# A change to a kernel

A Trainium2 kernel in raw Bass. Each change is traced through the code before it is run; then its result is given, and at the end why.

## The inputs

From the reference program:

~~~python
kernel_name = 'mk_adaln_d2_jaxref_r8_7cf5be'
~~~

The reference program's inputs, by name, type and shape:

~~~text
L0_attn_x: float32 [16, 256, 128]
L0_attn_w_q: float32 [128, 128]
L0_attn_w_k: float32 [128, 32]
L0_attn_w_v: float32 [128, 32]
L0_attn_w_o: float32 [128, 128]
L0_attn_norm_w: float32 [128]
L0_ffn_gate_w: float32 [128, 8]
L0_ffn_bias: float32 [8]
L0_ffn_up_w: float32 [8, 128, 512]
L0_ffn_up_b: float32 [8, 512]
L0_ffn_down_w: float32 [8, 512, 128]
L0_ffn_down_b: float32 [8, 128]
L0_ffn_sw_up: float32 [128, 512]
L0_ffn_sb_up: float32 [512]
L0_ffn_sw_down: float32 [512, 128]
L0_ffn_sb_down: float32 [128]
L0_c: float32 [16, 128]
L0_wmod: float32 [128, 768]
L1_attn_w_ln_z: float32 [128, 128]
L1_attn_b_ln_z: float32 [128]
L1_attn_w_dt: float32 [128, 128]
L1_attn_b_dt: float32 [128]
L1_attn_w_y: float32 [128, 128]
L1_attn_b_y: float32 [128]
L1_attn_w_yact: float32 [128, 128]
L1_attn_b_yact: float32 [128]
L1_attn_h0: float32 [128]
L1_attn_w_fc: float32 [512, 128]
L1_attn_b_fc: float32 [512]
L1_attn_w_fcact: float32 [512, 128]
L1_attn_b_fcact: float32 [512]
L1_attn_w_out: float32 [128, 512]
L1_attn_b_out: float32 [128]
L1_attn_g_sio: float32 [128]
L1_attn_g_ffn: float32 [128]
L1_ffn_W_r: float32 [128, 128]
L1_ffn_W_k: float32 [128, 128]
L1_ffn_W_v: float32 [128, 128]
L1_ffn_mu_r: float32 [128]
L1_ffn_mu_k: float32 [128]
L1_c: float32 [16, 128]
L1_wmod: float32 [128, 768]
~~~

## The kernel

This version passes the check below. Parts that the changes do not touch are left out, as marked.

~~~python
from contextlib import ExitStack
import numpy as np
import concourse.bass as bass
from concourse import mybir
F = mybir.dt.float32
R = mybir.dt.float32r
B16 = mybir.dt.bfloat16
ALU = mybir.AluOpType
ACT = mybir.ActivationFunctionType
AX = mybir.AxisListType
NB, S, D = 16, 256, 128
T = NB * S
CH = 512
NCH = T // CH
# ... lines 15 to 21 stand in the diff
S_CEN = 144 + 2 * NT
NSEL = S_CEN + 128
def constants():
    c = np.zeros((128, NCONST), np.float32)
    c[:, C_ID:C_ID + 128] = np.eye(128)
    c[:, C_MEAN:C_MEAN + 128] = 1.0 / 128
    i = np.arange(8)
    theta = np.power(np.float32(10000.0), (np.float32(-2.0) * (i // 2).astype(np.float32) / np.float32(8)))
    ang = np.arange(S, dtype=np.float32)[:, None] * theta[None, :].astype(np.float32)
    rf = np.cos(ang) + np.sin(ang) * np.where(np.arange(S) % 2 == 0, -1.0, 1.0)[:, None].astype(np.float32)
    for j in range(4):
        for k in range(3):
            c[32 * j + 8 * k:32 * j + 8 * k + 8, C_RF:C_RF + S] = rf.T
        c[32 * j + 16:32 * j + 24, C_QM] = -1.0
        c[32 * j + 8:32 * j + 16, C_KM] = -1.0
        c[32 * j:32 * j + 32, C_BM + j] = 1.0
        c[32 * j + 24:32 * j + 26, C_ON + j] = 1.0
    c[:, C_L:C_L + 64] = (np.arange(8)[None, :] < np.arange(8)[:, None]).reshape(1, 64)
    c[:, C_EPS + 0] = 1e-5
    c[:, C_EPS + 1] = 1.1920929e-07
    c[:, C_EPS + 2] = 1e-6
    sel = np.zeros((128, NSEL), np.float32)
    sel[:, S_UT:S_UT + 128] = (np.arange(128)[:, None] < np.arange(128)[None, :]) / 128.0
    sel[:, S_KE:S_KE + 8] = CAP * np.arange(8)
    sel[:, S_TH:S_TH + 8] = CH * np.arange(8)
    sel[:, S_IT:S_IT + NT] = np.arange(NT)
    sel[:, S_RT:S_RT + NT] = CH * np.arange(NT)
    sel[:, S_CEN:S_CEN + 128] = np.eye(128) - 1.0 / 128
    m = np.zeros((128, 128 + 512 + 512), np.float32)
    m[:, 0:128] = np.eye(128)
    q = np.arange(128)
    m[:, 128:640] = np.tile(np.where(q[None, :] > q[:, None], NEG, 0.0), (1, 4))
# ... lines 54 to 59 stand in the diff
    "rms_var": ("PE", 0.86, None), "rms_rs": ("ACT", 0.7, "rsqrt"), "rms_norm": ("DVE", 0.8, None), "zd": ("PE", 1.72, None), "rec": ("ACT", 2.1, "sigmoid"),
    "scan": ("DVE", 2.2, None), "yam": ("PE", 0.86, None), "ya": ("ACT", 0.7, "silu"), "ym": ("PE", 0.86, None),
    "y": ("DVE", 0.8, None), "hy": ("POOL", 1.45, None), "fam": ("PE", 0.86, None), "fm": ("PE", 0.86, None),
    "fa": ("ACT", 0.7, "silu"), "f": ("DVE", 0.8, None), "mom": ("PE", 0.86, None), "mo": ("DVE", 2.6, None),
    "mix0": ("POOL", 1.9, None), "mix1": ("DVE", 2.1, None), "km": ("PE", 0.86, None), "rm": ("PE", 0.86, None),
    "kact": ("ACT", 1.3, None), "ract": ("ACT", 0.7, "sigmoid"), "v1m": ("PE", 0.86, None), "mix5": ("DVE", 1.0, None),
    "ux": ("POOL", 1.4, None), "om": ("PE", 0.46, None), "yo": ("ACT", 0.6, None), "store": ("SP", 0.1, None),
}
HOP, SWITCH = 0.15, 1.3
class Ring:
    def __init__(self, ids, ends=None):
        self.ids, self.n = list(ids), 0
        self.ends = dict(ends or {})
    def take(self, end):
        k = self.ids[self.n % len(self.ids)]
        self.n += 1
# ... lines 76 to 84 stand in the diff
        self.steps, self.count, self.nth, self.slot, self.prior = [], {}, {}, {}, {}
    def put(self, stage, *key):
        self.count[stage] = self.nth[(stage, *key)] = self.count.get(stage, 0) + 1
        self.steps.append((stage, *key))
    def take(self, ring, what, *key, end):
        self.slot[(what, *key)], self.prior[(what, *key)] = ring.take(end)
def pipeline(gens, depth):
    gens, live = list(gens), []
    while gens or live:
        if gens and len(live) < depth:
            live.append(gens.pop(0))
        for g in list(live):
            if next(g, 1) == 1:
                live.remove(g)
def arrange(P, jobs, done):
    free, table, live = {}, None, []
    for rank, job in jobs:
        live.append([rank, job, 0.0, next(job)])
    while live:
        best = None
        for x in live:
            _, _, ready, (stage, key, takes, after) = x
            engine, held, wants = HELD[stage]
            if any((s, *k) not in done for s, *k in after):
                continue
            start = max([ready, free.get(engine, 0.0)] + [done[(s, *k)] + HOP for s, *k in after])
            gone = False
            for n, (ring, *_) in enumerate(takes):
                k, when = ring.free(done)
                if k is None or sum(r is ring for r, *_ in takes) > 1 and n and len(ring.ids) < 2:
                    gone = True
                    break
                start = max(start, when + HOP)
            if gone:
                continue
            switch = SWITCH if wants and table != wants else 0.0
            score = start + switch
            if best is None or score < best[0]:
                best = (score, x, start + switch + held)
        assert best, [x[3][0:2] for x in live]
        _, x, end = best
        stage, key, takes, _ = x[3]
        engine, held, wants = HELD[stage]
        for ring, what, wkey, ends in takes:
            k, _ = ring.free(done)
            P.slot[(what, *wkey)], P.prior[(what, *wkey)] = k, ring.ends.get(k, ())
            ring.ends[k] = (ends,)
        P.put(stage, *key)
        done[(stage, *key)] = free[engine] = end
        if stage == "gather":
            done[(stage, *key)] = end = end + 2.5
        table = wants or table
        x[2] = end + HOP
        x[3] = next(x[1], None)
        if x[3] is None:
            live.remove(x)
def weave(pairs):
    live = [[g, k, 0] for g, k in pairs]
    total = max(k for _, k, _ in live)
    for i in range(total):
        for x in live:
            while x[0] is not None and x[2] * total <= i * x[1]:
                x[2] += 1
                if next(x[0], 1) == 1:
                    x[0] = None
    for x in live:
        if x[0] is not None:
            for _ in x[0]:
                pass
SIGNALS = {
# ... lines 155 to 165 left out
    "rw_tp": "rows", "rw": "rows", "xt_tp": "xt", "xs": "xt", "up": "up", "gelu": "up", "down": "down", "ev": "ev",
    "cmb": "cmb", "fin": "fin1", "fin_bk": "fin2", "moe_x": "fin3", "cen": "lc",
# ... lines 168 to 170 left out
    "fa_mm": "fam", "fa": "fa", "f_mm": "fm", "hf": "f", "mo_mm": "mom", "mo": "mo", "l1_x": "mo",
# ... lines 172 to 174 left out
def schedule():
    P = Plan()
    put, take = P.put, P.take
    R0 = Ring(range(8))
    XC, SQ, RS_ = Ring(range(6)), Ring(range(4)), Ring(range(4))
# ... lines 180 to 194 left out
    def layernorm(c, s, ring, hold=True):
        take(ring, "ln_mean", c, s, end=("xc", c, s))
        take(XC, "xc", c, s, end=("h", c, s))
        put("ln_mean", c, s)
        yield
        take(SQ, "sq", c, s, end=("var", c, s))
# ... lines 201 to 206 left out
        take(RS_, "rs", c, s, end=("normed", c, s))
# ... lines 208 to 214 left out
    def rmsnorm(c, s, ring, hold=True):
        take(SQ, "rsq", c, s, end=("rvar", c, s))
# ... lines 217 to 222 left out
        take(RS_, "rrs", c, s, end=("xn", c, s))
# ... lines 224 to 233 left out
    pipeline([modulation()] + [first(c) for c in range(NCH)], NCH + 1)
    put("wq")
    XC, SQ, RS_ = (Ring(range(n), {k: r.ends[k] for k in range(n)}) for r, n in ((XC, 4), (SQ, 2), (RS_, 2)))
    RR = Ring([0, 1, 6], R0.ends)
    RV = Ring([7], R0.ends)
    RE = Ring([0, 1], {n: R0.ends[2 + 2 * n] + R0.ends[3 + 2 * n] for n in range(2)})
    LDT = Ring(range(2))
# ... lines 241 to 321 left out
    def stage1(b):
        if b < NB:
            if b == 0:
                projs[0] = project(0)
            if b % 2 == 0:
                yield from projs.pop(b // 2)
            put("spread", b)
            yield
            yield from maxima(b)
            if b % 2 and b + 1 < NB:
                projs[(b + 1) // 2] = p = project((b + 1) // 2)
                for _ in range(3):
                    next(p)
                    yield
    for _ in stage1(0):
        pass
    for b in range(NB + 1):
        weave([(stage1(b + 1), 20), (combine(b - 1) if b > 0 else iter(()), 8), (attend(b) if b < NB else iter(()), 6),
               (norm_route(b), 13)])
    ends = {**R0.ends, **{k: RR.ends[k] for k in (0, 1, 6)}, 7: RV.ends[7]}
    for n in range(2):
# ... lines 343 to 349 stand in the diff
        yield from dispatch(NCH - 1, RX)
        put("plan_tiles")
        yield
        put("plan_bias")
        for t in range(NF):
            put("fetch", t)
        yield
        put("plan_rows")
        yield
    def turn_weights():
        for n in range(6):
            take(RX, "tw", n, end=("tw_hi", n))
            put("tw", n)
            yield
            yield
    side = last_chunk()
    blocks = [(*u, k) for u in units for k in range(4)]
# ... lines 367 to 373 stand in the diff
            take(RU, "up", kind, u, k, end=("gelu", kind, u, k))
            take(GF, "gf", kind, u, k, end=("down", kind, u, k))
            put("up", kind, u, k)
            if kind == "s" and k == 1:
# ... lines 378 to 385 stand in the diff
        if n >= LAG:
            kind, u, k = blocks[n - LAG]
            if k == 0:
                take(RD, "down", kind, u, end=("ev", kind, u))
            put("down", kind, u, k)
            if k == 3:
                put("ev", kind, u)
                if kind == "t":
                    put("store_rows", u)
# ... lines 395 to 404 stand in the diff
        yield stage("lc", c, s, takes=[(BK, "lc", (c, s), ("normed", c, s))])
        yield stage("ln_sq", c, s, takes=[(SQ, "sq", (c, s), ("var", c, s))])
        yield stage("ln_var", c, s, takes=[(BK, "ln_var", (c, s), ("rs", c, s))])
        yield stage("ln_rs", c, s, takes=[(RS_, "rs", (c, s), ("normed", c, s))])
        yield stage("ln_norm", c, s, takes=[(XC, "xc", (c, s), ("h", c, s))])
        yield stage("ln_mod", c, s)
    def rmsnorm1(c, s):
        yield stage("rms_sq", c, s, takes=[(SQ, "rsq", (c, s), ("rvar", c, s))])
        yield stage("rms_var", c, s, takes=[(BK, "rms_var", (c, s), ("rrs", c, s))])
# ... lines 414 to 421 stand in the diff
        yield from layernorm1(c, "a1")
        yield from rmsnorm1(c, "g")
        yield stage("zd", c, takes=[(BK, "z", (c,), ("z", c)), (BK, "d", (c,), ("A", c))])
        yield stage("rec", c, takes=[(SZ, "sz", (c,), ("Bz", c)), (SD, "sd", (c,), ("Bz", c)), (AA, "A", (c,), ("hs", c))])
        yield stage("scan", c, takes=[(BZ, "Bz", (c,), ("y_mm", c))])
        yield stage("ym", c, takes=[(BK, "y_bk", (c,), ("y", c))])
        yield stage("y", c, takes=[(SD, "y", (c,), ("hy", c))], after=[("ya", c)])
        yield stage("hy", c)
        yield from rmsnorm1(c, "h")
    def gate1(c):
        yield stage("yam", c, takes=[(BK, "ya_bk", (c,), ("ya", c))], after=[("rms_norm", c, "g")])
# ... lines 433 to 439 stand in the diff
                    after=[("mom", c, k - 1)] if k else [])
    def channel(c):
        yield stage("mo", c, after=[("mom", c, 3)])
        yield from layernorm1(c, "f1")
        yield stage("mix0", c, takes=[(SZ, "mr", (c,), ("r_mm", c)), (SD, "mk", (c,), ("k_mm", c))])
        yield stage("mix1", c)
        yield stage("km", c, takes=[(BK, "k_bk", (c,), ("k_act", c))])
        yield stage("kact", c, takes=[(KK, "kk", (c,), ("v1_mm", c))])
        yield stage("v1m", c, takes=[(BK, "v1", (c,), ("u", c))])
        yield stage("mix5", c, takes=[(UT, "ut", (c,), ("o_tp", c))], after=[("ract", c)])
        yield stage("ux", c)
        yield stage("om", c, takes=[(BK, "o_bk", (c,), ("yo", c))])
        yield stage("yo", c, takes=[(YO, "yo", (c,), ("yo", c))])
        yield stage("store", c)
# ... lines 454 to 461 stand in the diff
    def __init__(self, eng):
        self.eng, self.seen = eng, {}
    def wait_ge(self, sem, value):
        if self.seen.get(id(sem), 0) < value:
            self.eng.wait_ge(sem, value)
            self.seen[id(sem)] = value
def build(nc, i, out):
    ctx = ExitStack()
    with ctx:
        program(nc, i, out, ctx)
ROWS = [("L0_attn_norm_w", 1), ("L0_ffn_down_b", 8), ("L0_ffn_sb_down", 1), ("L0_ffn_up_b", 32),
        ("L0_ffn_sb_up", 4), ("L1_attn_b_ln_z", 1), ("L1_attn_b_dt", 1), ("L1_attn_b_y", 1),
        ("L1_attn_b_yact", 1), ("L1_attn_h0", 1), ("L1_attn_b_fc", 4), ("L1_attn_b_fcact", 4),
        ("L1_attn_b_out", 1), ("L1_attn_g_sio", 1), ("L1_attn_g_ffn", 1), ("L1_ffn_mu_r", 1),
        ("L1_ffn_mu_k", 1)]
PLACE, NROW = {}, 0
for _name, _k in ROWS:
    PLACE[_name] = NROW
    NROW += _k
TURN = ((0, 2), (2, 4), (6, 1), (7, 4), (11, 4), (15, 4))
NAMES = ["L1_attn_w_ln_z", "L1_attn_w_dt", "L1_attn_w_y", "L1_attn_w_yact", "L1_ffn_W_r", "L1_ffn_W_k", "L1_ffn_W_v"]
def program(nc, i, out, ctx):
    P = schedule()
    slot, prior = P.slot, P.prior
    sems = {n: ctx.enter_context(nc.semaphore("s_" + n)) for n in SIGNALS}
    def at(signal, *key):
        return sems[signal], P.nth[(SIGNALS[signal], *key)]
    def sem(name):
        return ctx.enter_context(nc.semaphore(name))
    ld_const, ld_c, ld_self, ld_wqkv, ld_masks, ld_wo, ld_gate, ld_rows_act = (
        sem("ld_" + n) for n in ("const", "c", "self", "wqkv", "masks", "wo", "gate", "rows_act"))
    ld_rows_pool = sem("ld_rows_pool")
# ... lines 494 to 500 stand in the diff
    XD = nc.dram_tensor("expert_rows", (E * CAP, D), F, kind="Internal").ap()
    YD = nc.dram_tensor("expert_out", (NT * CH, D), F, kind="Internal").ap()
    part, moe = ExitStack(), ExitStack()
    def sb(name, shape, dt=F, where=None):
        return (where or ctx).enter_context(nc.sbuf_tensor(name, shape, dt))
    PS = ctx.enter_context(nc.psum_tensor("PS", [128, 4096], F))
    def bank(*use):
        k = slot[use]
        return PS[:, 512 * k:512 * k + 512]
    X = sb("X", [128, T])
    H = sb("H", [128, NB, S + 2])
    XN = sb("XN", [128, T])
    CT = sb("CT", [128, NCONST])
    ident = CT[:, C_ID:C_ID + 128]
    mean = CT[:, C_MEAN:C_MEAN + 128]
    SEL = sb("SEL", [128, NSEL])
    upper, ebase, steps512 = SEL[:, S_UT:S_UT + 128], SEL[:, S_KE:S_KE + 8], SEL[:, S_TH:S_TH + 8]
    centre, tile_no, tile_row = SEL[:, S_CEN:S_CEN + 128], SEL[:, S_IT:S_IT + NT], SEL[:, S_RT:S_RT + NT]
    five = sb("five", [128, 5 * CH])
    ZT, SU, SDN, HT0, HT1 = five_ = [five[:, CH * k:CH * k + CH] for k in range(5)]
    SDN = SDN.rearrange("p (k h) -> p k h", k=4)
    HT = [a.rearrange("p (k d) -> p k d", k=4) for a in (HT0, HT1)]
    MASK, SL, MS = sb("MASK", [128, NCH, 4, 8]), sb("SL", [128, NCH, 4, 8]), sb("MS", [128, 4, 8])
    WS = sb("WS", [128, NCH, 4, 9])
    IU, IG = sb("IU", [128, NCH, 2, 4], mybir.dt.uint32), sb("IG", [128, 2, NCH * 4], mybir.dt.uint32)
    W01 = sb("W01", [128, 2, NCH * 4])
    RUN, m1, s1 = sb("RUN", [128, NCH, 8]), sb("m1", [128, 4]), sb("s1", [128, 4])
# ... lines 528 to 535 left out
    keep = [[sb(f"{n}{k}", [128, CH]) for k in range(m)] for n, m in (("xc", 4), ("sq", 2), ("rs", 2))]
    PT0 = [sb(f"PA{k}", [128, 4, 4, S], where=part) for k in range(2)]
    xin = PT0[1][:, :, :, :].rearrange("p a b n -> p (a b n)").rearrange("p (a k d) -> p a k d", a=NCH, k=4)
# ... lines 539 to 553 left out
    ldt = [sb(f"qt{k}", [128, CH], where=part) for k in range(2)]
    ldh = [sb(f"qr{k}", [128, CH], R, where=part) for k in range(2)]
    QS = [sb(f"QS{k}", [128, 4, CH], R, where=part) for k in range(2)]
    QM = [sb(f"QM{k}", [128, 4, S], R, where=part) for k in range(2)]
    KZ = [sb(f"KZ{k}", [128, 4, S], R, where=part) for k in range(2)]
    KS = sb("KS", [128, CH], R, where=part)
    MX = [sb(f"MX{k}", [128, 2, 4, 4], where=part) for k in range(2)]
    MH = [sb(f"MH{k}", [128, 2, 4, 4], R, where=part) for k in range(2)]
    MP = sb("MP", [128, 2, 4, 4, 32], where=part)
    PT1 = [sb(f"PB{k}", [128, 4, 4, 128], where=part) for k in range(2)]
    OT = sb("OT", [128, 4, S], where=part)
    pre_b = PT1[1][:, :, :, :].rearrange("p j g n -> p (j g n)")
    pre_o = OT[:, :, :].rearrange("p g n -> p (g n)")
    scr_pre = [a + b for a, b in zip(keep, ([pre_b[:, CH * k:CH * k + CH] for k in (0, 1)], [pre_b[:, CH * k:CH * k + CH] for k in (2, 3)],
                                            [pre_o[:, CH * k:CH * k + CH] for k in (0, 1)]))]
    SN = [sb(f"SN{k}", [128, 128], where=part) for k in range(2)]
    RC = [sb(f"RC{k}", [128, 16], where=part) for k in range(2)]
    ST = sb("ST", [128, S], where=part)
    rf2 = CT[:, C_RF:C_RF + S].unsqueeze(1).to_broadcast([128, 2, S])
    SCALE = 1.0 / float(np.sqrt(np.float32(8)))
    part.close()
    outn = [sb(f"on{k}", [128, 4, 128]) for k in range(2)]
    WL = sb("WL", [128, 19, 128])
# ... lines 577 to 590 stand in the diff
    LE, OH, PL = sb("LE", [128, NT, 9], where=moe), sb("OH", [128, NT, 8], where=moe), sb("PL", [128, NT, 8], where=moe)
    pt = [sb(f"pt{k}", [128, NT], where=moe) for k in range(2)]
    UP = sb("UP", [128, NT, 4, 8], where=moe)
    UB = sb("UB", [128, NT, 4], where=moe)
    R3 = [sb(f"R3_{k}", [128, NCH * 4, 8], where=moe) for k in range(2)]
# ... lines 596 to 605 stand in the diff
    od = out.rearrange("b s d -> (b s) d").rearrange("(c k p) d -> c p k d", k=4, p=128)
    def scratch(s):
        return {"a0": scr_pre, "q": scr_pre, "f0": keep}.get(s, scr_l1 if s in ("h", "f1") else None)
    def xc_of(c, s):
        return (scratch(s) or scr_l1)[0][slot["xc", c, s]][:, :]
    def sq_of(what, c, s):
        return (scratch(s) or scr_l1)[1][slot[what, c, s]][:, :]
    def rs_of(what, c, s):
        return (scratch(s) or scr_l1)[2][slot[what, c, s]][:, :]
    def col(n):
        return CT[:, n:n + 1]
    def vec(name, k=0):
        return V[:, PLACE[name] + k:PLACE[name] + k + 1]
    def mod(l, k, b):
        return MOD[:, l, k, b:b + 1]
    def hc(c):
        return H[:, 2 * c:2 * c + 2, 1:S + 1]
    def hb(b):
        return H[:, b, 1:S + 1]
    def two(ap):
        return ap.rearrange("p (a n) -> p a n", a=2)
    def chunk(a, c):
        return a[:, CH * c:CH * c + CH]
    def shared(c):
        return chunk(XN, c).rearrange("p (k d) -> p k d", k=4)
    def prologue_done():
        return at("xn", NCH - 1, "q")
    def x_ready(c, s):
        return {"a0": ("x_in", c), "f0": ("att_x", 2 * c + 1), "a1": ("moe_x", c), "f1": ("l1_x", c)}[s]
# ... lines 635 to 640 stand in the diff
            w.wait_ge(*at("silu", l))
            w.wait_ge(ld_const, 16)
            for e in prior["silu_t", l]:
                w.wait_ge(*at(*e))
            pe.transpose(bank("silu_t", l)[:, 0:16], sg[:, l, 1, :], ident[0:16, 0:16]).then_inc(sems["silu_tp"], 1)
        def modmm(l):
            w.wait_ge(*at("silu_T", l))
            w.wait_ge(ld_wmod[l], 16)
            for e in prior["modmm", l]:
                w.wait_ge(*at(*e))
            for k in range(6):
                m = pe.matmul(bank("modmm", l)[:, 16 * k:16 * k + 16], wmod[:, l, 128 * k:128 * k + 128], scT[:, l, :],
                              start=True, stop=True)
            m.then_inc(sems["mod_mm"], 1)
        def vecs():
            w.wait_ge(ld_rows_act, 16 * len(ROWS[::3]))
            w.wait_ge(ld_rows_pool, 16 * (len(ROWS) - len(ROWS[::3])))
# ... lines 658 to 809 left out
        def rows(c):
            w.wait_ge(*at("wst", c))
            w.wait_ge(zeroed, 5)
            for e in prior["rows", c]:
                w.wait_ge(*at(*e))
            for k in range(4):
                m = pe.transpose(bank("rows", c)[0:9, 128 * k:128 * k + 128], WS[:, c, k, :], ident)
            m.then_inc(sems["rw_tp"], 1)
        def xt(t):
            w.wait_ge(ld_t[t % NF], 48 * (t // NF + 1))
            for e in prior["xt", t]:
                w.wait_ge(*at(*e))
            for k in range(4):
                m = pe.transpose(bank("xt", t)[:, 128 * k:128 * k + 128], XT[t % NF][:, k, :], ident)
            m.then_inc(sems["xt_tp"], 1)
        def up(kind, u, k):
            bk, f = bank("up", kind, u, k), slice(128 * k, 128 * k + 128)
            for e in prior["up", kind, u, k]:
                w.wait_ge(*at(*e))
            if kind == "s":
                w.wait_ge(*at("h", u, "f0"))
                w.wait_ge(ld_shared, 64)
                pe.matmul(two(bk), SU[:, f], hc(u), start=True, stop=True).then_inc(sems["up"], 1)
            else:
                w.wait_ge(*at("xs", u))
                pe.matmul(bk, WU[u % NF][:, f], XS[slot["xs", u]][:, :], start=True, stop=True).then_inc(sems["up"], 1)
        def down(kind, u, k):
            bk, g = bank("down", kind, u), GF[slot["gf", kind, u, k]]
            wd = SDN if kind == "s" else WD[u % NF]
            w.wait_ge(*at("gelu", kind, u, k))
            for e in prior["down", kind, u]:
                w.wait_ge(*at(*e))
            for t in range(4):
                b = slice(128 * t, 128 * t + 128)
                m = pe.matmul(bk[:, b], g[:, b], wd[:, k, :], start=(k == 0 and t == 0),
                              stop=(k == 3 and t == 3 and kind == "t"))
            if kind == "s" and k == 3:
                w.wait_ge(*at("rw", u))
                for t in range(4):
                    b = slice(128 * t, 128 * t + 128)
                    m = pe.matmul(bk[:, b], WT[slot["wts", u]][:, b], DB[:, :], start=False, stop=(t == 3))
            m.then_inc(sems["down"], 1)
# ... lines 852 to 858 left out
        def tw(n):
# ... lines 860 to 862 left out
            for k in range(kn):
                w.wait_ge(ld_w1, 16 * (sum(m for _, m in TURN[:3]) + 3))
# ... lines 865 to 899 left out
        def mom(c, k):
            w.wait_ge(*at("hf", c, k))
# ... lines 902 to 904 left out
            pe.matmul(bank("mo", c), WL[:, 15 + k, :], hf[slot["hf", c, k]][:, :], start=(k == 0), stop=(k == 3)
# ... lines 906 to 931 left out
        do = {"silu_t": silu_t, "modmm": modmm, "vecs": vecs, "load": load, "ln_mean": ln_mean, "ln_var": ln_var,
              "rms_var": rms_var, "pj": pj, "pj_v": pj_v, "mx": mx, "qm": qm, "at": attend, "pv": pv, "nrm": nrm, "st": st,
              "wo": wo_, "rt_mm": rt_mm, "ht": ht, "dp": dp, "rows": rows, "xt": xt, "up": up, "down": down, "fin2": fin2, "tw": tw,
              "lc": lc, "zd": zd, "yam": yam, "ym": ym, "fam": fam, "fm": fm, "mom": mom, "km": km, "rm": rm, "v1m": v1m, "om": om}
        for stage, *key in P.steps:
            if stage in do:
                do[stage](*key)
    def vector(dve):
        w = Waits(dve)
        done = [0]
        def own(ins):
            done[0] += 1
            ins.then_inc(own_dve, 1)
            return own_dve, done[0]
# ... lines 946 to 955 left out
        def modmm(l):
# ... lines 957 to 963 left out
            for n, k in enumerate((2, 5)):
# ... lines 965 to 1083 left out
        def rt_tie(c):
            gt, ge = GT[:, :, :, :], GE[:, :, :, :]
            low = CT[:, C_L:C_L + 64].rearrange("p (a b) -> p a b", a=8).unsqueeze(1).to_broadcast([128, 4, 8, 8])
            w.wait_ge(own_dve, done[0])
# ... lines 1088 to 1090 left out
        def rt_rank(c):
            w.wait_ge(own_dve, done[0])
# ... lines 1093 to 1097 left out
        def rt_sum(c):
            w.wait_ge(own_dve, done[0])
# ... lines 1100 to 1123 left out
        def plan_tiles():
            n, cnt, first, off, step = (a[:, :] for a in p8)
            w.wait_ge(*at("dp_ix", NCH - 1))
# ... lines 1127 to 1130 left out
            t = own(dve.tensor_tensor(n, RUN[:, NCH - 1], ebase, ALU.subtract))
# ... lines 1132 to 1139 left out
            dve.tensor_scalar(step[:, 1:8], cnt[:, 0:7], -float(CH), float(CAP), ALU.mult, ALU.add)
# ... lines 1141 to 1143 left out
            own(dve.scalar_tensor_tensor(off, first, -float(CH), ebase, ALU.mult, ALU.add))
            t = own(dve.tensor_tensor(LE[:, :, 0:8], first.unsqueeze(1).to_broadcast([128, NT, 8]),
                                      tile_no.unsqueeze(2).to_broadcast([128, NT, 8]), ALU.is_le))
            w.wait_ge(*t)
            own(dve.tensor_reduce(pt[0][:, :], LE[:, :, 0:8], AX.X, ALU.add))
            t = own(dve.tensor_tensor(PL[:, :, :], LE[:, :, 0:8], step.unsqueeze(1).to_broadcast([128, NT, 8]), ALU.mult))
# ... lines 1150 to 1155 left out
            dve.tensor_scalar(EI[:, 1, :], pt[1][:, :], float(E * CAP - CH), None, ALU.min).then_inc(sems["pl_ei"], 1)
        def plan_bias():
            o = PLACE["L0_ffn_up_b"]
            ub = V[:, o:o + 32].rearrange("p (e k) -> p k e", k=4).unsqueeze(1).to_broadcast([128, NT, 4, 8])
# ... lines 1160 to 1162 left out
            t = own(dve.tensor_tensor(UP[:, :, :, :], OH[:, :, :].unsqueeze(2).to_broadcast([128, NT, 4, 8]), ub, ALU.mult))
            w.wait_ge(*t)
            dve.tensor_reduce(UB[:, :, :], UP[:, :, :, :], AX.X, ALU.add).then_inc(sems["pl_ub"], 1)
        def plan_rows():
# ... lines 1167 to 1169 left out
            w.wait_ge(own_dve, done[0])
            t = own(dve.tensor_tensor(a, sl, off.unsqueeze(1).to_broadcast([128, NCH * 4, 8]), ALU.subtract))
# ... lines 1172 to 1179 left out
            t = own(dve.tensor_tensor(b, a, hi32[:, :].unsqueeze(2).to_broadcast([128, NCH * 4, 8]), ALU.is_equal))
# ... lines 1181 to 1185 left out
            t = own(dve.tensor_reduce(sum32[:, :], ws, AX.X, ALU.add))
            w.wait_ge(*t)
            dve.tensor_tensor(W01[:, 1, :], sum32[:, :], W01[:, 0, :], ALU.subtract).then_inc(sems["pl_w"], 1)
        def xt(t):
            w.wait_ge(*at("xt_tp", t))
            w.wait_ge(*at(*att_done))
            for e in prior["xs", t]:
                w.wait_ge(*at(*e))
            dve.tensor_copy(XS[slot["xs", t]][:, :], bank("xt", t)).then_inc(sems["xs"], 1)
        def ev(kind, u):
            w.wait_ge(*at("down", kind, u, 3))
            if kind == "s":
                w.wait_ge(*at("v_mm", u))
                w.wait_ge(*at("pj_mm", u, 4))
                dve.tensor_copy(chunk(XN, u), bank("down", kind, u)).then_inc(sems["ev"], 1)
                return
            if u >= 3:
# ... lines 1203 to 1210 stand in the diff
                for k in range(4):
                    m = dve.scalar_tensor_tensor(sh[:, k, :], g[n][:, k, :], W01[:, n, 4 * c + k:4 * c + k + 1], sh[:, k, :],
                                                 ALU.mult, ALU.add)
                    if k == 3 and n == 0:
                        t = own(m)
                        w.wait_ge(*t)
            m.then_inc(sems["cmb"], 1)
        def fin1(c):
            m, v = mab[:, c % 2, :], shared(c)
            w.wait_ge(*at("cmb", c))
            if c > 1:
                w.wait_ge(*at("fin", c - 2))
            t = own(dve.tensor_reduce(m, v, AX.X, ALU.max, apply_absolute_value=True))
            w.wait_ge(*t)
            t = own(dve.tensor_scalar(m, m, 0.1, 1e-6, ALU.mult, ALU.add))
            w.wait_ge(*t)
            t = own(dve.reciprocal(m, m))
# ... lines 1228 to 1259 left out
        def f_(c, k):
            w.wait_ge(*at("f_mm", c, k))
            w.wait_ge(*at("fa", c, k))
            for e in prior["hf", c, k]:
                w.wait_ge(*at(*e))
            dve.scalar_tensor_tensor(hf[slot["hf", c, k]][:, :], bank("f_bk", c, k), vec("L1_attn_b_fc", k), fa[slot["fa", c, k]][:, :],
                                     ALU.add, ALU.mult).then_inc(sems["hf"], 1)
# ... lines 1267 to 1293 left out
        do = {"silu": silu, "silu_t": silu_t, "modmm": modmm, "vecs": vecs, "ln_mean": ln_mean, "ln_norm": ln_norm,
              "rms_norm": rms_norm, "pj": pj, "pj_low": pj_low, "spread": spread, "mx": mx, "mh": mh, "qm": qm, "nrm": nrm,
              "wo": wo_, "rt_mm": rt_mm, "rt_cmp": rt_cmp, "rt_tie": rt_tie, "rt_rank": rt_rank, "rt_sum": rt_sum,
              "rt_out": rt_out, "dp": dp, "plan_tiles": plan_tiles, "plan_bias": plan_bias, "plan_rows": plan_rows, "xt": xt, "ev": ev,
              "cmb": cmb, "fin1": fin1,
              "fin3": fin3, "scan": scan, "y": y, "f": f_, "mo": mo, "mix1": mix1, "mix5": mix5}
        for stage, *key in P.steps:
            if stage in do:
                do[stage](*key)
    def scalar(act):
        w = Waits(act)
        for n, (name, k) in enumerate(ROWS):
# ... lines 1306 to 1349 left out
        def attend(b, u):
# ... lines 1351 to 1357 left out
            if b == 1:
                w.wait_ge(*at("x_tp", NCH - 1))
# ... lines 1360 to 1382 left out
        def ht(c):
            w.wait_ge(*at("ht_tp", c))
            if c > 1:
                w.wait_ge(scattered[c % 2], 128 * (c // 2))
            act.activation(HT[c % 2].rearrange("p k d -> p (k d)"), bank("ht", c), ACT.Copy).then_inc(sems["ht"], 1)
        def rows(c):
            w.wait_ge(*at("rw_tp", c))
            w.wait_ge(*at(*att_done))
            for e in prior["wts", c]:
                w.wait_ge(*at(*e))
            act.activation(WT[slot["wts", c]][:, :], bank("rows", c)[0:9, :], ACT.Copy).then_inc(sems["rw"], 1)
        def up(kind, u, k):
            bias = vec("L0_ffn_sb_up", k) if kind == "s" else UB[:, u, k:k + 1]
            w.wait_ge(*at("up", kind, u, k))
            w.wait_ge(*at("vec"))
            w.wait_ge(*at(*att_done))
            if kind == "t":
                w.wait_ge(*at("pl_ub"))
            for e in prior["gf", kind, u, k]:
                w.wait_ge(*at(*e))
            act.activation(GF[slot["gf", kind, u, k]][:, :], bank("up", kind, u, k), ACT.Gelu, bias=bias).then_inc(sems["gelu"], 1)
# ... lines 1404 to 1425 left out
        def fa_(c, k):
            w.wait_ge(*at("fa_mm", c, k))
            for e in prior["fa", c, k]:
                w.wait_ge(*at(*e))
            act.activation(fa[slot["fa", c, k]][:, :], bank("fa_bk", c, k), ACT.Silu, bias=vec("L1_attn_b_fcact", k)
                           ).then_inc(sems["fa"], 1)
        def kact(c):
# ... lines 1433 to 1436 left out
            own_value = P.nth["kact", c]
# ... lines 1438 to 1453 left out
        do = {"silu": silu, "load": load, "ln_sq": ln_sq, "ln_rs": ln_rs, "rms_sq": rms_sq, "rms_rs": rms_rs, "pj": pj,
              "pj_v": pj_v, "at": attend, "ot": ot, "st": st, "rt_sig": rt_sig, "ht": ht, "rows": rows, "up": up,
              "tw": tw, "rec": rec, "ya": ya, "fa": fa_, "kact": kact, "ract": ract, "yo": yo_}
        for stage, *key in P.steps:
            if stage in do:
                do[stage](*key)
# ... lines 1460 to 1466 left out
    def gpsimd(pool):
        w = Waits(pool)
        for n, (name, k) in enumerate(ROWS):
# ... lines 1470 to 1502 left out
            pool.memset(MP[:, :, :, :, :], 0.0).then_inc(zeroed, 1)
        def spread(b):
            w.wait_ge(*at("low", b // 2, 4))
            if b > 1:
                w.wait_ge(*at("at_mm", b - 2, 5))
            for j in range(2, 4):
                m = pool.tensor_scalar(KZ[b % 2][:, j, :], KS[:, S * (b % 2):S * (b % 2) + S].bitcast(F), col(C_BM + j),
                                       col(C_ON + j), ALU.mult, ALU.add)
            m.then_inc(sems["kz_p"], 1)
        def scatter(c, k):
            w.wait_ge(*at("dp_ix", c))
            w.wait_ge(*at("ht", c))
            w.wait_ge(zero_rows, 16 * 16)
            for n in range(2):
                pool.indirect_dma_start(out=XD[:, :], out_offset=bass.IndirectOffsetOnAxis(ap=IU[:, c, n, k:k + 1], axis=0),
                                        in_=HT[c % 2][:, k, :], in_offset=None).then_inc(scattered[c % 2], 16)
        def gather(c):
# ... lines 1520 to 1530 stand in the diff
            pool.tensor_tensor(hc(c), hc(c), two(sd[slot["y", c]]), ALU.add).then_inc(sems["hy"], 1)
        def mix0(c):
            xp = H[:, 2 * c:2 * c + 2, 0:S]
            w.wait_ge(*at("h", c, "f1"))
            w.wait_ge(*at("vec2"))
            for e in prior["mr", c]:
                w.wait_ge(*at(*e))
            pool.tensor_scalar(two(sz[slot["mr", c]]), xp, omr, 0.0, ALU.mult, ALU.add)
            for e in prior["mk", c]:
                w.wait_ge(*at(*e))
            pool.tensor_scalar(two(sd[slot["mk", c]]), xp, omk, 0.0, ALU.mult, ALU.add).then_inc(sems["mix0"], 1)
        def ux(c):
            u = ut[slot["ut", c]][:, :]
            w.wait_ge(*at("u", c))
            pool.tensor_tensor(u, chunk(X, c), u, ALU.add).then_inc(sems["ux"], 1)
        do = {"ln_mod": ln_mod, "wq": wq, "spread": spread, "scatter": scatter, "gather": gather,
              "hy": hy, "mix0": mix0, "ux": ux}
        for stage, *key in P.steps:
            if stage in do:
                do[stage](*key)
    def sync(sp):
# ... lines 1552 to 1564 left out
        for c in range(4, NCH):
# ... lines 1566 to 1572 left out
        for n in range(16):
            sp.dma_start(XD[2048 * n:2048 * n + 2048].rearrange("(p a r) d -> p a (r d)", a=4, r=4),
                         ZT[:, :].unsqueeze(1).to_broadcast([128, 4, CH])).then_inc(zero_rows, 16)
        sp.dma_start(SU[:, :], i["L0_ffn_sw_up"]).then_inc(ld_shared, 16)
        sp.dma_start(SDN[:, :, :], i["L0_ffn_sw_down"].rearrange("(k p) h -> p k h", p=128)).then_inc(ld_shared, 16)
        def plan_tiles():
            w.wait_ge(*at(*att_done))
            sp.dma_start(DB[0:8, :], i["L0_ffn_down_b"]).then_inc(ld_shared, 16)
            sp.dma_start(DB[8:9, :], i["L0_ffn_sb_down"].rearrange("(a p) -> a p", p=128)).then_inc(ld_shared, 16)
        def fetch(t):
            k = t % NF
            w.wait_ge(*at(*att_done))
            w.wait_ge(*at("pl_ei"))
            if t >= NF:
                w.wait_ge(*at("down", "t", t - NF, 3))
            ex = sp.value_load(EI[0:1, 0, t:t + 1], min_val=0, max_val=E - 1)
            row = sp.value_load(EI[0:1, 1, t:t + 1], min_val=0, max_val=E * CAP - CH)
# ... lines 1590 to 1592 left out
            for n in range(2):
                w.wait_ge(scattered[n], 64 * NCH)
            sp.dma_start(XT[k][:, :, :], XD[bass.ds(row, CH), :].rearrange("(p k) d -> p k d", k=4)).then_inc(ld_t[k], 16)
        def store_rows(t):
            w.wait_ge(*at("ev", "t", t))
            sp.dma_start(YD[CH * t:CH * t + CH, :].rearrange("(p k) d -> p (k d)", k=4), YT[t % 3][:, :]
                         ).then_inc(rows_out[t % 3], 16)
# ... lines 1600 to 1615 left out
        for stage, *key in P.steps:
            if stage in do:
                do[stage](*key)
        for k in range(3):
            sp.wait_ge(stored[k], 16 * sum(slot["yo", c] == k for c in range(NCH)))
# ... lines 1621 to 1632 left out
def kernel(**inputs):
# ... lines 1634 to 1643 left out
    for name, a in given.items():
        arrays["in_" + name] = a
        args[name] = nc.dram_tensor("in_" + name, a.shape, mybir.dt.from_np(a.dtype), kind="ExternalInput").ap()
    out = nc.dram_tensor("out_0", (NB, S, D), F, kind="ExternalOutput").ap()
# ... lines 1648 to 1650 left out
~~~

## The check

Each version is built for the chip and then run in the instruction-level simulator with its race detector on. The run must end, and the outputs must be finite and agree with the reference within bounds. A version can fail by a data race, a semaphore race, a deadlock, NaN or inf, wrong values, a read of memory that it has not written, or a refusal by the build. The simulator fills memory that was never written with NaN and refuses most reads of bytes that still belong to an earlier tile.

## Change 1, to the kernel above

~~~diff
--- before.py
+++ after.py
@@ -15,7 +15,7 @@
 E, FF = 8, 512
 NEG = -1.0e38
 NT = (2 * T) // CH + E - 1
-LAG, NF, CAP = 3, 3, T
+NS, LAG, NF, CAP, GB = 5, 3, 3, T, 6
 C_ID, C_MEAN, C_RF, C_L, C_QM, C_KM, C_BM, C_ON, C_EPS = 0, 128, 256, 512, 576, 577, 578, 582, 586
 NCONST = 590
 S_UT, S_KE, S_TH, S_IT, S_RT = 0, 128, 136, 144, 144 + NT
@@ -54,6 +54,7 @@
     m[:, 640:1152] = np.tile(np.where(q[None, :] < q[:, None], NEG, 0.0), (1, 4))
     return c, m, sel
 HELD = {
+    "up": ("PE", 0.9, None), "rows": ("PE", 0.45, None), "down": ("PE", 0.45, None), "ev": ("DVE", 0.7, None),
     "gather": ("POOL", 10.2, None), "cmb": ("DVE", 2.3, None), "fin1": ("DVE", 2.3, None), "fin2": ("PE", 0.5, None),
     "fin3": ("DVE", 1.0, None), "lc": ("PE", 0.86, None), "ln_sq": ("ACT", 0.65, None), "ln_var": ("PE", 0.86, None),
     "ln_rs": ("ACT", 0.7, "rsqrt"), "ln_norm": ("DVE", 0.7, None), "ln_mod": ("POOL", 1.3, None), "rms_sq": ("ACT", 0.65, None),
@@ -76,9 +77,11 @@
         prior, self.ends[k] = self.ends.get(k, ()), (end,)
         return k, prior
     def free(self, done):
-        at = [(max([done.get((SIGNALS[s], *key), -1.0) for s, *key in self.ends.get(k, ())], default=0.0), n, k)
-              for n, k in enumerate(self.ids)]
-        at = [x for x in at if x[0] >= 0.0]
+        at = []
+        for n, k in enumerate(self.ids):
+            ends = [done.get((SIGNALS[s], *key)) for s, *key in self.ends.get(k, ())]
+            if None not in ends:
+                at.append((max(ends, default=0.0), n, k))
         return (min(at)[2], min(at)[0]) if at else (None, None)
 class Plan:
     def __init__(self):
@@ -343,7 +346,7 @@
         ends[2 + 2 * n] = ends[3 + 2 * n] = RE.ends[n]
     RU, RD, RX = Ring(range(4), ends), Ring(range(4, 6), ends), Ring(range(6, 8), ends)
     GF, WTS, XS = Ring(range(6)), Ring(range(2)), Ring(range(2))
-    units = [("s", c) for c in range(NCH)] + [("t", t) for t in range(NT)]
+    units = [("s", c) for c in range(NS)] + [("t", t) for t in range(NT)]
     def last_chunk():
         yield from layernorm(NCH - 1, "f0", RX, False)
         yield from route(NCH - 1, RX)
@@ -367,7 +370,7 @@
     for n in range(len(blocks) + LAG):
         if n < len(blocks):
             kind, u, k = blocks[n]
-            if (kind, u, k) == ("s", NCH - 1, 0):
+            if (kind, u, k) == ("s", NS - 1, 0):
                 for _ in side:
                     pass
                 side = turn_weights()
@@ -378,8 +381,8 @@
                 take(WTS, "wts", u, end=("down", "s", u, 3))
                 take(RX, "rows", u, end=("rw", u))
                 put("rows", u)
-            if k == 2 and (u if kind == "t" else u - NCH) + 1 in range(NT):
-                t = (u if kind == "t" else u - NCH) + 1
+            if k == 2 and (u if kind == "t" else u - NS) + 1 in range(NT):
+                t = (u if kind == "t" else u - NS) + 1
                 take(RX, "xt", t, end=("xs", t))
                 take(XS, "xs", t, end=("up", "t", t, 3))
                 put("xt", t)
@@ -395,10 +398,14 @@
                     if u + NF < NT:
                         put("fetch", u + NF)
         next(side, 1)
+        if n < 4 * NS:
+            next(side, 1)
     BK = Ring(range(8), {**RU.ends, **RD.ends, **RX.ends})
     t_moe = (("moe_x", 0),)
-    XC, SQ, RS_ = (Ring(range(n), {**r.ends, n - 1: t_moe, n - 2: t_moe}) for r, n in ((XC, 6), (SQ, 4), (RS_, 4)))
-    SZ, SD, AA, BZ, HF, FA, KK, RA, UT, YO, ON = (Ring(range(n)) for n in (4, 4, 3, 3, 6, 6, 3, 3, 2, 3, 2))
+    t_shared = t_moe + tuple(("down", "s", c, 3) for c in range(NS, NCH))
+    XC, SQ, RS_ = (Ring(range(n), {**r.ends, n - 1: t_shared, n - 2: t_shared}) for r, n in ((XC, 6), (SQ, 4), (RS_, 4)))
+    GOT = Ring(range(GB))
+    SZ, SD, AA, BZ, HF, KK, RA, UT, YO, ON = (Ring(range(n)) for n in (4, 4, 3, 3, 6, 3, 3, 2, 3, 2))
     def stage(name, *key, takes=(), after=()):
         return name, key, [(ring, what, wkey, end) for ring, what, wkey, end in takes], list(after)
     def layernorm1(c, s):
@@ -414,8 +421,8 @@
         yield stage("rms_rs", c, s, takes=[(RS_, "rrs", (c, s), ("xn", c, s))])
         yield stage("rms_norm", c, s)
     def mixer(c):
-        yield stage("gather", c)
-        yield stage("cmb", c)
+        yield stage("gather", c, takes=[(GOT, "got", (c,), ("cmb", c))])
+        yield stage("cmb", c, after=[("ev", "s", c)])
         yield stage("fin1", c, takes=[(ON, "on", (c,), ("fin_bk", c))])
         yield stage("fin2", c, takes=[(BK, "fin2", (c,), ("moe_x", c))])
         yield stage("fin3", c)
@@ -433,7 +440,7 @@
         yield stage("ya", c, takes=[(SZ, "ya", (c,), ("y", c))])
     def hidden(c, k):
         yield stage("fam", c, k, takes=[(BK, "fa_bk", (c, k), ("fa", c, k))], after=[("rms_norm", c, "h")])
-        yield stage("fa", c, k, takes=[(FA, "fa", (c, k), ("hf", c, k))])
+        yield stage("fa", c, k, takes=[(GF, "fa", (c, k), ("hf", c, k))])
         yield stage("fm", c, k, takes=[(BK, "f_bk", (c, k), ("hf", c, k))])
         yield stage("f", c, k, takes=[(HF, "hf", (c, k), ("mo_mm", c, k))])
         yield stage("mom", c, k, takes=[(BK, "mo", (c,), ("mo", c))] if k == 0 else [],
@@ -454,8 +461,21 @@
     def receive(c):
         yield stage("rm", c, takes=[(BK, "r_bk", (c,), ("r_act", c))], after=[("mix1", c)])
         yield stage("ract", c, takes=[(RA, "rr", (c,), ("u", c))])
+    def late():
+        blocks = [(c, k) for c in range(NS, NCH) for k in range(4)]
+        for n in range(len(blocks) + LAG):
+            if n < len(blocks):
+                c, k = blocks[n]
+                yield stage("up", "s", c, k, takes=[(BK, "up", ("s", c, k), ("gelu", "s", c, k)), (GF, "gf", ("s", c, k), ("down", "s", c, k))])
+                if k == 1:
+                    yield stage("rows", c, takes=[(BK, "rows", (c,), ("rw", c)), (WTS, "wts", (c,), ("down", "s", c, 3))])
+            if n >= LAG:
+                c, k = blocks[n - LAG]
+                yield stage("down", "s", c, k, takes=[(BK, "down", ("s", c), ("ev", "s", c))] if k == 0 else [])
+    def late_out(c):
+        yield stage("ev", "s", c, after=[("down", "s", c, 3)])
     done = {(s, *key): 0.0 for s, *key in P.steps}
-    arrange(P, [(c, job) for c in range(NCH) for job in (mixer(c), gate1(c), hidden(c, 0), hidden(c, 1), hidden(c, 2), hidden(c, 3),
+    arrange(P, [(0, late())] + [(c, late_out(c)) for c in range(NS, NCH)] + [(c, job) for c in range(NCH) for job in (mixer(c), gate1(c), hidden(c, 0), hidden(c, 1), hidden(c, 2), hidden(c, 3),
                                                         channel(c), receive(c))], done)
     return P
 class Waits:
@@ -494,7 +514,7 @@
     ld_x = [sem(f"ld_x{c}") for c in range(NCH)]
     ld_wmod = [sem(f"ld_wmod{l}") for l in range(2)]
     ld_shared, zero_rows, ld_t = sem("ld_shared"), sem("zero_rows"), [sem(f"ld_t{k}") for k in range(NF)]
-    scattered, rows_out, gathered = ([sem(f"{n}{k}") for k in range(m)] for n, m in (("scattered", 2), ("rows_out", 3), ("gathered", NCH)))
+    scattered, rows_out, gathered = ([sem(f"{n}{k}") for k in range(m)] for n, m in (("scattered", 2), ("rows_out", 3), ("gathered", GB)))
     ld_w1 = sem("ld_w1")
     stored = [sem(f"stored{k}") for k in range(3)]
     zeroed, own_dve, own_act = sem("zeroed"), sem("own_dve"), sem("own_act")
@@ -577,14 +597,14 @@
     gates = sb("gates", [128, 8 * CH])
     win = gates[:, 0:19 * 128].rearrange("p (k d) -> p k d", k=19)
     mab = sb("mab", [128, 2, 4])
+    GF = [sb(f"GF{k}", [128, CH]) for k in range(6)]
+    WT = [sb(f"WT{k}", [9, CH]) for k in range(2)]
+    DB = sb("DB", [9, 128])
     WU = [sb(f"WU{k}", [128, FF], where=moe) for k in range(NF)]
     WD = [sb(f"WD{k}", [128, 4, 128], where=moe) for k in range(NF)]
     XT = [sb(f"XT{k}", [128, 4, 128], where=moe) for k in range(NF)]
     XS = [sb(f"XS{k}", [128, CH], where=moe) for k in range(2)]
-    GF = [sb(f"GF{k}", [128, CH], where=moe) for k in range(6)]
     YT = [sb(f"YT{k}", [128, CH], where=moe) for k in range(3)]
-    WT = [sb(f"WT{k}", [9, CH], where=moe) for k in range(2)]
-    DB = sb("DB", [9, 128], where=moe)
     EI = sb("EI", [128, 2, NT], mybir.dt.int32, moe)
     p8 = [sb(f"p8_{k}", [128, 8], where=moe) for k in range(5)]
     p64 = [sb(f"p64_{k}", [128, 8, 8], where=moe) for k in range(2)]
@@ -596,10 +616,10 @@
     hi32, sum32 = (sb(n, [128, NCH * 4], where=moe) for n in ("hi32", "sum32"))
     moe.close()
     scr_l1 = [a + b for a, b in zip(keep, (five_[0:2], five_[2:4], [five_[4], sb("lrs1", [128, CH])]))]
-    got = [[sb(f"got{c}_{n}", [128, 4, 128]) for n in range(2)] for c in range(NCH)]
+    got = [[sb(f"got{c}_{n}", [128, 4, 128]) for n in range(2)] for c in range(GB)]
     sz, sd = ([gates[:, CH * k:CH * k + CH] for k in range(o, o + 4)] for o in (0, 4))
     aa, bz, kk, rr = ([sb(f"{n}{k}", [128, CH]) for k in range(3)] for n in ("aa", "bz", "kk", "rr"))
-    hf, fa = ([sb(f"{n}{k}", [128, CH]) for k in range(6)] for n in ("hf", "fa"))
+    hf, fa = [sb(f"hf{k}", [128, CH]) for k in range(6)], GF
     ut = [sb(f"ut{k}", [128, CH]) for k in range(2)]
     yo = [sb(f"yo{k}", [128, CH]) for k in range(3)]
     wl = {n: WL[:, k, :] for k, n in enumerate(NAMES)}
@@ -635,6 +655,9 @@
     def h_ready(c, s):
         return {"q": ("h", c, "a0"), "g": ("h", c, "a1"), "h": ("hy", c)}[s]
     att_done = ("att_x", NB - 1)
+    def got_ready(c):
+        b = slot["got", c]
+        return gathered[b], 128 * sum(slot["got", a] == b for a in range(NCH) if P.nth["gather", a] <= P.nth["gather", c])
     def tensor(pe):
         w = Waits(pe)
         def silu_t(l):
@@ -1203,8 +1226,8 @@
                 w.wait_ge(rows_out[u % 3], 16 * (u // 3))
             dve.tensor_copy(YT[u % 3][:, :], bank("down", kind, u)).then_inc(sems["ev"], 1)
         def cmb(c):
-            sh, g = shared(c), got[c]
-            w.wait_ge(gathered[c], 128)
+            sh, g = shared(c), got[slot["got", c]]
+            w.wait_ge(*got_ready(c))
             w.wait_ge(*at("pl_w"))
             w.wait_ge(*at("ev", "s", c))
             for n in range(2):
@@ -1520,11 +1543,14 @@
             for k in range(3):
                 w.wait_ge(rows_out[k], 16 * len(range(k, NT, 3)))
             w.wait_ge(*at("pl_ix"))
+            b = slot["got", c]
+            for e in prior["got", c]:
+                w.wait_ge(*at(*e))
             for n in range(2):
                 for k in range(4):
-                    pool.indirect_dma_start(out=got[c][n][:, k, :], out_offset=None, in_=YD[:, :],
+                    pool.indirect_dma_start(out=got[b][n][:, k, :], out_offset=None, in_=YD[:, :],
                                             in_offset=bass.IndirectOffsetOnAxis(ap=IG[:, n, 4 * c + k:4 * c + k + 1], axis=0)
-                                            ).then_inc(gathered[c], 16)
+                                            ).then_inc(gathered[b], 16)
         def hy(c):
             w.wait_ge(*at("y", c))
             w.wait_ge(*at("h", c, "a1"))
~~~

### Trace

1. The hunks in order.
- Constants: NS = 5 (shared units done early), GB = 6 (gather buffers).
- `HELD`: entries for `up`, `rows`, `down`, `ev`.
- `Ring.free`: a slot is free only if every end is done.
- `units`: shared chunks 0..4, then t 0..22; the `side` drain and the `xt` offset follow NS, with a second `next(side, 1)` while n < 20.
- Rings: `t_shared` on the last two slots of XC, SQ, RS_; new GOT; FA replaced by GF.
- `mixer`: `gather` takes GOT, `cmb` comes after `ev s c`. `hidden`: `fa` takes GF.
- `late()` and `late_out(c)` run shared chunks 5..7 on BK, GF and WTS inside `arrange`.
- `gathered`: 6 semaphores. GF, WT and DB leave `moe`. `got`: 6 pairs. `fa` = GF.
- `got_ready`, `cmb` and the Pool `gather` use the slot.

2. Early loop. Blocks n = 0..19 are shared chunks 0..4. At n = 16, block ("s",4,0), `side` is drained, so `plan_tiles`, `plan_bias`, fetches 0..2 and `plan_rows` are all in the step list. At n = 18, k = 2, u - NS + 1 = 0, so `xt` 0 is put, after fetch 0. For u = 3 the value is -1, outside range. For t = 22 the value is 23, outside range(NT). t 0 starts at n = 20, after its `xt`. `turn_weights` needs 12 calls of `next`; 4 blocks give two each and the rest come singly. It finishes.

3. Does `up("s",0,..)` still get `ld_shared` 64? SU and SDN give 32, and the two DB loads in the sync `plan_tiles` give 32. That step waits only for `att_x`. No early `up` result feeds it in the printed lines. Closed by `w.wait_ge(*at(*att_done))`.

4. RX has two banks, and the denser `side` calls change who follows whom. Each step remains in one list, and every engine walks that list. `rows`, `xt` and `tw` end in their own step's copy. The ends inside `route` and `dispatch` are left out. Two calls per block put fewer `rows` takes between their steps than one call did, so a bank is less likely to be retaken while held.

5. Late keys. `late` gives slots ("up","s",c,k), ("gf","s",c,k), ("rows",c), ("wts",c), ("down","s",c). The code reads `bank("up", kind, u, k)`, `slot["gf", kind, u, k]`, `bank("rows", c)`, `slot["wts", u]`, `bank("down", kind, u)`. All match, and `prior` has the same keys.

6. Late order for c = 5: n = 0 up k0; n = 1 up k1, rows 5; n = 2 up k2; n = 3 up k3, down k0; n = 6 up (6,2), down k3. `down` k3 waits `rw` 5, put at n = 1. Up to four GF slots are held out of six. Each `down` waits for its own `gelu`. `ev` follows `down` 3 and waits `at("down", kind, u, 3)`. Does the split accumulation mix with others? The bank is held until `ev`, and only k = 0, t = 0 has `start`. The Trainium skill's PSUM page says that such a matmul clears the bits over the whole bank and the quadrants it writes, so the other columns overwrite first and then accumulate. Other banks are untouched. Closed.

7. Who could overwrite the late inputs? H of chunk 5 holds the `f0` result. `ln_mod(5,"a1")` rewrites it, but mixer 5 goes gather, cmb, fin1..3, then layernorm, and `cmb` waits `at("ev","s",5)`, which follows `down` 3, which follows all four ups in PE order and through gelu. `shared(5)` in XN is written by `ev` and then read by `cmb` under that wait. WS, SU, SDN, V, DB and WT are all outside `moe`. Closed.

8. SU and SDN are also scratch. `scr_l1` gives XC slots 4, 5 = ZT, SU; SQ slots 2, 3 = SDN, HT0; RS_ slots 2, 3 = HT1, lrs1. `t_shared` sits on n-1 and n-2 of each and holds `moe_x` 0 and down ("s",5..7,3). `free` returns such a slot only when all four are scheduled, and `prior` carries the four names, each resolvable by `at`. The old `max(..., -1.0)` would have freed a slot after one of them; the rewritten `free` refuses a `None`. The consuming waits for `xc` and `sq` are in left-out bodies, which already had to honour `moe_x` through `prior`.

9. GF shared with `fa`. The first `fa` in a slot gets prior ("down",...), and `fa_` waits it. A later `gf` after `fa` would get ("hf",...), and ACT `up` waits it. `f_` reads `fa[slot["fa", c, k]]`, where `fa` is GF. Closed by both `for e in prior` loops.

10. Gather ring. Gathers 0..5 take the six slots. Gather 6 finds a slot whose end ("cmb",a) is scheduled and waits it on Pool. Eight DMAs of 16 give 128. For the second user `got_ready` gives 256. Can increments of both mix? Gather 6 issues after `cmb` a, which had waited for 128. Each in-flight buffer has its own semaphore, as the DMA page of the Trainium skill asks. Closed by `for e in prior["got", c]`.

11. Does the build-time arranger stick? `late` is first in `live`, ready at 0, on an idle PE: 12 ups at 0.9, 3 rows at 0.45, 12 downs at 0.45, about 18 of model time. Gathers cost 10.2 each, so gather 5 ends beyond 60 and `ev` 5 is long scheduled. `fin1` waits `fin` c-2; gathers tie on ready time and the first in the list wins, so order 0..7 holds. Could `zd`, with two BK takes, find only one free bank? The check loop does not reserve the first, so the second `free` could give None. Most of the late bank use is over before chunk 0 gets that far, so the pressure there is close to the old one. Not excluded, but unlikely.

12. Addresses after `moe.close()`. Per partition from the moe base: WU, WD, XT 18432 bytes, XS to 22528, YT to 28672, then EI and the plan tables. The new layout has lrs1 0..2048, got to 26624, aa from there. `got` covers WU1, WU2, WD, XT, XS, YT0 and YT1. The YT reads are stores, and `gather` waits for all `rows_out`, which implies every t `ev`, `down` and `xt`. aa onwards covers YT2, EI, p8 and the tables; their writer comes after `cmb`, which waits `pl_w`, and UB was read before the t downs. lrs1 is gated by `moe_x` 0. Closed. Final-phase space: got -8192, fa -12288, GF +12288, WT +4096, DB +512, so it falls by 3584. The moe phase keeps its total.

13. GF, WT and DB now lie where WU, WD and XT lay, over the closed `part` region. Their first writers are ACT `up`, ACT `rows` and the SP load, and each waits `att_done`. The moved WU, WD and XT are loaded under the same wait, XS too. p8 follows `dp_ix` 7, which depends on the last chunk's `f0` and so on `att_x`. Closed.

14. Semaphore totals. `down`, `ev`, `up` and `rw` are numbered by step order, and each has one producing engine walking that order, so at("ev","s",5) lies above all t values and is reached only after them. `ev` 5 on DVE also waits `v_mm` and `pj_mm`, long passed. Closed.

15. Weighing. No printed line gives a certain fault. The riskiest new access is the late read of SU, SDN and H after the moe phase; it is closed by `t_shared` with the all-ends rule in `free`, and by `cmb` waiting for `ev`. What remains is an arranger shortage at `zd` or an unseen hold on RX. The forecast is that the version passes.

Verdict before the run: it passes the check (chance of passing: 82 in 100).

### Result

The version failed with a data race.

~~~text
PsumBankConflict: PSUM bank conflict (core 0): PE WRITE(PS) and the earlier DVE READ(PS) both use PSUM bank 4, partitions 0-31, and nothing orders them: the earlier instruction is DVE instruction #786 and engine PE is only synchronized with DVE instructions through #785.
Prior Instruction I-5505 : DVE TensorCopy wait:S[rows_out0]>=112 out=[dt.float32@YT0_set:[[512, 128], [1, 512]]] in=[dt.float32@PS_set+2048:[[4096, 128], [1, 512]]]  update:S[s_ev]++1
Current Instruction I-3231 :  PE Matmult out=[dt.float32@PS_set+2048:[[4096, 128], [1, 512]]] in=[dt.float32@H_set+2581:[[4128, 128], [258, 2], [1, 256]], dt.float32@five_set+896:[[2560, 128], [1, 128]]] start_tensor_calc=True stop_tensor_calc=True tile_size=(128, 128) tile_position=(0, 0)  update:S[s_up]++1
~~~

## Trying a fix

The PE matmul reads `H` at 2581 = 258·10 + 1 (chunk 5) and `five` at 896 = 512 + 384 (`SU`, k = 3): `up("s",5,3)`, writing bank 4. DVE #786 waits for `rows_out0` at 112 = 16·7: `ev("t",21)`, reading bank 4. `RU`, `RD` and `RX` each copy all of `ends`, then update only their own banks. In `{**RU.ends, **RD.ends, **RX.ends}` the untouched copy in `RX` overwrites banks 0 to 5, so bank 4 gets `RE.ends[1]` instead of `("ev","t",21)`. Formerly the wait for `rows_out` in `gather` hid this; the `late()` job which the change adds to `arrange` uses `BK` before it. The repair must take each bank's end from its owning ring, which mends banks 0 to 5 together. The other printed ring handovers keep the right ends.

~~~diff
--- before.py
+++ after.py
@@ -401,5 +401,5 @@
         if n < 4 * NS:
             next(side, 1)
-    BK = Ring(range(8), {**RU.ends, **RD.ends, **RX.ends})
+    BK = Ring(range(8), {k: r.ends[k] for r in (RU, RD, RX) for k in r.ids})
     t_moe = (("moe_x", 0),)
     t_shared = t_moe + tuple(("down", "s", c, 3) for c in range(NS, NCH))
~~~

Bank 4 now hands `("ev","t",21)` to `prior["up","s",5,3]`, and PE waits for it; banks 0 to 3 wait for their last `gelu`, bank 5 for `ev("t",22)`. All these steps stand in `done` at 0.0, as the stale ends likely did, so slots and order should stay and no space changes. The waits point to earlier steps, so a deadlock is unlikely. The remaining risk is a later fault in `GOT`, the shared `GF` or the scratch on `SU`, which the first race hid. Chance of passing: 85 in 100.

The patched version passed the check.

The pass confirms that bank ownership was the fault, and the one-line patch cures it: each bank hands on the last end of the ring that owns it. No order beyond a bank's true last reader is added, and nothing of the change is given up. Bank 5's exposure, mended by the same line, was not tested alone; the patched version was not run on a chip.

## Why change 1 failed

The deciding rule is that one quadrant of a bank may be written again only after its last reader, on another engine, has finished and something orders the write behind it; it comes from the message and the Trainium skill's PSUM page. By that page a chip is exposed too: an overlap on one bank and quadrant raises `PSUM_COLLISION` and corrupts reads. Before the change, first use of `BK` likely began behind `gather` and `cmb`.

The trace in hindsight. No step visited `BK = Ring(range(8), {**RU.ends, **RD.ends, **RX.ends})`. Step 5 matched slot and `prior` keys without asking what the first `prior` of each bank contains. Step 6 closed with "Other banks are untouched", looking only at the bits that `start` clears. Step 11 weighed bank pressure, and step 15 named SU, SDN and H as the riskiest access, leaving out the PSUM handover. Its sentence "No printed line gives a certain fault" was false, since the BK line is such a line.

The assumption was that BK inherited the MoE phase's last users, though the printed constructor and the line that builds the three rings show otherwise. Step 11 noted that `late` is ready at 0 on an idle PE; that same fact takes the first BK takes out from behind the gather chain.

Banks 0 to 3 were covered even so, because each `down("t",22,k)` had waited for its `gelu`. Bank 5, with tile 22's `ev`, was exposed to the first late `down`.

To carry over. When a change starts new work directly on a pool merged from several rings, evaluate the merged end of every slot, including which dict wins on duplicate keys. Then check that the first take of each slot is ordered after the slot's true last use.
